# A change to a kernel

A Trainium2 kernel in raw Bass. Each change is traced through the code before it is run; then its result is given, and at the end why.

## The inputs

The reference program's inputs, by name, type and shape:

~~~text
L0_attn_x: float32 [1, 2048, 128]
L0_attn_Wq: float32 [128, 128]
L0_attn_Wk: float32 [128, 128]
L0_attn_Wv: float32 [128, 128]
L0_attn_Wqkv: float32 [384, 128]
L0_attn_bqkv: float32 [384]
L0_attn_Wop: float32 [32, 128]
L0_attn_W2: float32 [1, 32]
L0_attn_b2: float32 [1]
L0_ffn_Wqkv: float32 [6, 128, 3072]
L0_ffn_q_scale: float32 [6, 64]
L0_ffn_k_scale: float32 [6, 64]
L0_ffn_Wo: float32 [6, 1024, 128]
L0_ffn_ln_g: float32 [6, 128]
L0_ffn_ln_b: float32 [6, 128]
L0_ffn_W1: float32 [6, 128, 682]
L0_ffn_b1: float32 [6, 682]
L0_ffn_W2: float32 [6, 341, 128]
L0_ffn_b2: float32 [6, 128]
~~~

## The kernel

This version passes the check below. Parts that the changes do not touch are left out, as marked.

~~~python
from contextlib import ExitStack
import concourse.bass as bass
from concourse import mybir
F32 = mybir.dt.float32
I32 = mybir.dt.int32
BF16 = mybir.dt.bfloat16
ALU = mybir.AluOpType
ACT = mybir.ActivationFunctionType
AX = mybir.AxisListType.X
P = 128
L = 2048
D = 128
HALF = D // 2
TILES = L // P
DEPTH = 6
HEADS = 16
DH = 64
PAIRS = HEADS // 2
INNER = HEADS * DH
WIN = 32
# ... lines 21 to 28 left out
PAD = WIN
EPS = 1e-5
QK_SCALE = 8.0
NEG = -1e30
MAGIC = float(0x5F3759DF)
ROOT_SCALE = 13.337610077832958
# ... lines 35 to 41 stand in the diff
GD = D // GH
LEARNED = 32
WINDOWS = (32.0, 64.0, 128.0, 256.0)
BIG = 1e18
class Step:
    def __init__(self, s, block):
        self.s, self.block = s, block
    def on(self, lag):
        return 0 <= self.s - lag < UNITS
    def unit(self, lag):
        return self.s - lag
    def tiles(self, u):
        return self.block * UNITS + min(max(u + 1, 0), UNITS)
    def duo_on(self, lag):
        return (self.s - lag) % 2 == 0 and 0 <= (self.s - lag) // 2 < DUOS
    def duo(self, lag):
        return (self.s - lag) // 2
    def duos(self, d):
        return self.block * DUOS + min(max(d + 1, 0), DUOS)
    def roots(self, s):
        full = self.block * (UNITS + 3)
        return full + (max(s + 1, 0) if s < UNITS else UNITS + min((s - UNITS) // 2 + 1, 3))
# ... lines 64 to 77 left out
def wait(eng, sem, value):
    if value > 0:
        eng.wait_ge(sem, value)
# ... lines 81 to 83 left out
def build(nc, x, fWqkv, fqs, fks, fWo, fg, fb, fW1, fb1, fW2, fb2,
# ... lines 85 to 89 left out
    with ctx:
        def sb(name, shape, dt=F32):
            return ctx.enter_context(nc.sbuf_tensor(name, shape, dt))
        def sem(name):
            return ctx.enter_context(nc.semaphore(name))
        x_res = sb("x_res", [P, TILES, D])
        stream = sb("stream", [P, PAD + L + 2])
        spare = sb("spare", [P, P], BF16)
        rope = sb("rope", [P, TILES, 4 * DH])
        qk_gain = sb("qk_gain", [P, DEPTH, 4 * DH])
# ... lines 100 to 109 left out
        w_qk = sb("w_qk", [P, 2, 2 * INNER])
# ... lines 111 to 116 left out
        ARENA = 30400
        arena = sb("arena", [P, ARENA])
        used = [0]
        def carve(n):
            a = arena[:, used[0]:used[0] + n]
            used[0] += n
            assert used[0] <= ARENA, used[0]
            return a
# ... lines 125 to 129 left out
        zeroed = used[0]
        stage0 = used[0]
        raw = [carve(INNER) for _ in range(2)]
        square = [carve(INNER) for _ in range(2)]
        swapped = skewed(INNER)
        used[0] += 2
        rot = [[carve(INNER) for _ in range(2)] for _ in range(2)]
# ... lines 137 to 142 stand in the diff
        gelu = carve(HCH * W2T).rearrange("p (c t) -> p c t", c=HCH)
        hid = carve(HCH * W2T).rearrange("p (c t) -> p c t", c=HCH)
        small0 = used[0]
# ... lines 146 to 154 left out
        small1 = used[0]
        table = [skewed(4 * DH) for _ in range(3)]
        f_wv, f_wo, f_wvt = carve(INNER), carve(INNER), carve(INNER)
        rows_in, rows_out = rot[1][0], rot[1][1]
        xn_late, xn_t_late = rows_in[:, 0:W2T], rows_out[:, 0:W2T]
        gelu_late = rows_in[:, W2T:W2T + HCH * W2T].rearrange("p (c t) -> p c t", c=HCH)
# ... lines 161 to 168 stand in the diff
        g_v = carve(L).rearrange("p (t d) -> p t d", d=D)
        g_dist = carve(L)
        g_s = [[carve(L) for _ in range(2)] for _ in range(2)]
        g_pt = [carve(L) for _ in range(GH)]
        g_mask = [[carve(L) for _ in range(2)],
                  [w_vo[:, 1].rearrange("p h n -> p (h n)"), w_qk[:, 1, :]]]
        g_relu, g_in = g_pt[0], g_pt[1]
# ... lines 176 to 188 left out
        G_UNITS = TILES * GH // 2
        g_chunks, g_groups = [], []
        for n in range(G_UNITS):
            keys = L - n // 2 * P
            widths = [min(512, keys - c) for c in range(0, keys, 512)]
            first = len(g_chunks) and g_chunks[-1][-1][0] + 1
            g_chunks.append([(first + c, c, w) for c, w in enumerate(widths)])
            first = len(g_groups) and g_groups[-1][-1][0] + 1
# ... lines 197 to 206 stand in the diff
        S = ctx.enter_context(nc.psum_tensor("ps_s", [P, 1024], F32))
        H = [ctx.enter_context(nc.psum_tensor(f"ps_h{n}", [P, 512], F32)) for n in range(2)]
        def s_bank(k, e):
            return (A, S)[k % 2][:, e * 512:e * 512 + 512]
        def t_bank(gidx):
            return (T[0], T[1], H[1][:])[gidx % 3]
        def start_bank(g):
            return (T[0], T[1], S[:, 0:512], S[:, 512:1024])[g]
        def post_banks(g):
            return ((T[0], T[1]), (A[:, 0:512], A[:, 512:1024]), (T[0], T[1]), (H[0][:], H[1][:]))[g]
        def ln_bank(n, g):
            return (A[:, 0:512], A[:, 512:1024], T[0], T[1])[g] if n == 1 else start_bank(g)
        def late_bank(d, c):
            return (S[:, 0:512], S[:, 512:1024])[c % 2] if d == LATE + 1 else H[c % 2][:]
        def query_bank(g):
            return (S[:, 0:512], S[:, 512:1024], A[:, 0:512], T[0])[g]
        def late(blk, d):
# ... lines 224 to 232 stand in the diff
            sem, "ln_stats ln_mv ln_rstd ln_norm ln_ps ln_lo".split())
        post_ps, post_add, stream_in = map(sem, "post_ps post_add stream_in".split())
        fold_in, wvt_ps, wvt_sb, vo_ps, vo_sb, bias_ps, bias_sb, w1g_done, fold_out0, fold_out1 = map(
            sem, "fold_in wvt_ps wvt_sb vo_ps vo_sb bias_ps bias_sb w1g_done fold_out0 fold_out1".split())
        fold_out = (fold_out0, fold_out1)
        (table_ready, proj_q, proj_k, raw_q, raw_k, sq_q, sq_k, t1_q, t1_k, red_q, red_k, sw_q, sw_k, add_q, add_k,
         root_step, root_done, rot_q, rot_k) = map(
            sem, ("table_ready proj_q proj_k raw_q raw_k sq_q sq_k t1_q t1_k red_q red_k sw_q sw_k add_q add_k "
                  "root_step root_done rot_q rot_k").split())
        (qt_ps, qt_sb, kt_ps, kt_sb, halo, scores_ps, max_done, sub_done, exp_done, sum_done, rsum_done, prob_done) = map(
            sem, ("qt_ps qt_sb kt_ps kt_sb halo scores_ps max_done sub_done exp_done sum_done rsum_done "
                  "prob_done").split())
        (primed, masked) = map(sem, "primed masked".split())
        (xw_ps, xw_sb, pt_sb, mean_ps, mean_a, mean_t) = map(
            sem, "xw_ps xw_sb pt_sb mean_ps mean_a mean_t".split())
        (mix_ps, y1_ps, res1, cen_ps, var_done, xn_done, xnt_ps, xnt_sb, h_ps, gelu_done, hid_done, y2_ps, res2) = map(
            sem, "mix_ps y1_ps res1 cen_ps var_done xn_done xnt_ps xnt_sb h_ps gelu_done hid_done y2_ps res2".split())
        (g_qin, g_qin_sb, g_relu_sb, g_q_ps, g_k_ps, g_q_sb, g_k_sb, g_v_ps, g_v_sb) = map(
            sem, "g_qin g_qin_sb g_relu_sb g_q_ps g_k_ps g_q_sb g_k_sb g_v_ps g_v_sb".split())
        g_w2_done, g_hps, g_hsb, g_zps, g_zc, g_thr_done = map(
            sem, "g_w2_done g_hps g_hsb g_zps g_zc g_thr_done".split())
        g_sps, g_msk, g_smx, g_nmx, g_exp = map(sem, "g_sps g_msk g_smx g_nmx g_exp".split())
        g_tps, g_pt_sb, g_ops, g_otsb, g_ops2, g_rsd, g_upd = map(
            sem, "g_tps g_pt_sb g_ops g_otsb g_ops2 g_rsd g_upd".split())
        CONST_DMAS, GAIN_DMAS, LATE_DMAS = 4, 7, 15
        G_DMAS = 7 + GH
# ... lines 259 to 269 stand in the diff
                             fWo[layer].rearrange("(c p) n -> p c n", p=P)).then_inc(fold_in, 16)
            def load_w1(layer):
                sp.dma_start(w_1[:, layer % 2, :], fW1[layer]).then_inc(w1_in, 16)
            def load_w2(layer, landed):
                sp.dma_start(w_2[:, layer % 2, :].rearrange("p (c n) -> p c n", c=HCH), fW2[layer]).then_inc(landed, 16)
            def load_qk(layer):
                sp.dma_start(w_qk[:, layer % 2, :], fWqkv[layer][:, 0:2 * INNER]).then_inc(w_in, 16)
                load_w2(layer, w_in)
# ... lines 278 to 302 stand in the diff
                    sp.dma_start(b1_in[0:CHUNK[c], :, c, e],
                                 fb1[:, e * HID + c * P:e * HID + c * P + CHUNK[c]].rearrange("l k -> k l"),
                                 allow_slow_non_contiguous=True)\
                      .then_inc(late_in, 16)
            load_w2(0, late_in)
            def shift_rows(st):
                u = st.unit(0)
                here, above = x_win[u % 3], x_win[(u - 1) % 3]
                sp.wait_ge(xw_sb, st.tiles(u))
                wait(sp, mean_ps, st.tiles(u - 3))
                sp.dma_start(here[WIN:P, 0, :], here[0:P - WIN, 1, :]).then_inc(shifted[u % 3], 16)
                sp.dma_start(here[0:WIN, 0, :], above[P - WIN:P, 1, :]).then_inc(shifted[u % 3], 16)
            def store_folded(layer):
                sp.wait_ge(vo_sb, 2 * layer + 2)
                sp.wait_ge(w1g_done, layer + 1)
                sp.dma_start(vo_scr[layer], w_vo[:, layer % 2].rearrange("p h n -> p (h n)"))\
                  .then_inc(fold_out[layer % 2], 16)
                sp.dma_start(w1_scr[layer], w_1[:, layer % 2, :]).then_inc(fold_out[layer % 2], 16)
            def first_stack(st):
# ... lines 322 to 325 left out
                if u == 5:
                    store_folded(0)
                    sp.wait_ge(vo_ps, 2)
# ... lines 329 to 332 left out
                if layer < DEPTH and layer >= 2 and t == 8:
                    sp.wait_ge(y2_ps, (layer - 1) * TILES // 2)
                    sp.wait_ge(fold_out[layer % 2], 32 * (layer // 2))
                    load_w1(layer)
                    load_qk(layer)
                if layer < DEPTH and t == 14:
                    store_folded(layer)
                    if layer + 1 < DEPTH:
                        sp.wait_ge(vo_ps, 2 * layer + 2)
                        load_fold(layer + 1)
            def second_stack(st):
# ... lines 344 to 348 left out
                if 2 <= layer < DEPTH and t == 8:
                    sp.wait_ge(y2_ps, DUOS + (layer - 1) * TILES // 2)
# ... lines 351 to 353 left out
            for n in range(2):
                sp.wait_ge(fold_out[n], 32 * DEPTH // 2)
            sp.wait_ge(red_k, UNITS)
            sp.wait_ge(add_k, UNITS)
            for dst, src in ((g_dist, c_dist), (g_w[:, 0:D], aWqT), (g_w[:, D:4 * D], aWqkvT),
# ... lines 359 to 362 left out
                sp.dma_start(dst, src).then_inc(g_win, 16)
            load_qk(0)
            load_folded(0)
            sp.wait_ge(g_nmx, G_UNITS)
# ... lines 367 to 369 left out
            for g in range(4):
                sp.wait_ge(post_add, 4 + g + 1)
                sp.dma_start(out[0].rearrange("(t p) d -> p t d", p=P)[:, 4 * g:4 * g + 4, :],
                             x_res[:, 4 * g:4 * g + 4, :]).then_inc(out_done, 16)
            sp.wait_ge(out_done, 4 * 16)
        @block.gpsimd
        def _(pool):
            pool.memset(half_pow[:], -0.5).then_inc(misc_done, 1)
            def layer_norm_rstd(part):
                n, t0, t1 = LN_PARTS[part]
                pool.wait_ge(ln_mv, part + 1)
                pool.tensor_scalar(rstd[:, t0:t1], mv[:, t0:t1, 1], EPS, None, ALU.add).then_inc(ln_rstd, 1)
                pool.wait_ge(ln_rstd, 2 * part + 1)
                pool.tensor_tensor(rstd[:, t0:t1], rstd[:, t0:t1], half_pow[:, t0:t1], ALU.pow).then_inc(ln_rstd, 1)
            def make_table(st, u):
                wait(pool, t1_k, st.tiles(u - 3))
                wait(pool, sw_k, st.tiles(u - 3))
                if st.block == 0 and u == 4:
                    pool.wait_ge(late_in, 16 * LATE_DMAS)
                pool.tensor_tensor(table[u % 3], rope[:, u % TILES, :], qk_gain[:, u // TILES, :], ALU.mult)\
                    .then_inc(table_ready, 1)
            def body(st):
                def swap_halves(u, n, raw_s, sw_s):
# ... lines 393 to 395 left out
                    pool.tensor_tensor(swapped.rearrange("p (c d) -> p c d", d=DH),
                                       raw[n].rearrange("p (c d) -> p c d", d=DH),
                                       tab.unsqueeze(1).to_broadcast([P, HEADS, DH]), ALU.mult).then_inc(sw_s, 1)
# ... lines 399 to 403 left out
                def normalise(u, n, add_s, rot_s):
# ... lines 405 to 407 left out
                    pool.tensor_tensor(r, r, rn[u % 2][:, n * HEADS:(n + 1) * HEADS].unsqueeze(2)
                                       .to_broadcast([P, HEADS, DH]), ALU.mult).then_inc(rot_s, 1)
                u = st.unit(0)
                if st.on(0):
# ... lines 412 to 419 left out
                    if u + 2 < UNITS:
                        make_table(st, u + 2)
            def zero_blocks():
                pool.memset(arena[:, 0:zeroed], 0.0).then_inc(zero_done, 1)
# ... lines 424 to 440 stand in the diff
            def layer_norm_stats(part):
                n, t0, t1 = LN_PARTS[part]
                for t in range(t0, t1):
                    last = dve.bn_stats(stats[:, t, :], x_res[:, t, :])
                last.then_inc(ln_stats, 1)
                dve.wait_ge(ln_stats, part + 1)
                for t in range(t0, t1):
                    last = dve.bn_aggr(mv[:, t, :], stats[:, t, :])
                last.then_inc(ln_mv, 1)
            def layer_norm(part):
                n, t0, t1 = LN_PARTS[part]
                dve.wait_ge(ln_rstd, 2 * part + 2)
                dve.wait_ge(ln_mv, part + 1)
                for t in range(t0, t1):
                    done = dve.tensor_scalar(ln_tile(n, t), x_res[:, t, :], mv[:, t, 0:1],
                                             rstd[:, t:t + 1], ALU.subtract, ALU.mult)
                    if t % 4 == 3:
                        done.then_inc(ln_norm, 1)
            def post(n, g):
                dve.wait_ge(post_ps, 4 * n + g + 1)
                for h, bank in enumerate(post_banks(g)):
                    dst = x_res[:, 4 * g:4 * g + 4, h * HALF:(h + 1) * HALF]
# ... lines 463 to 468 stand in the diff
                a, b = (0 if st.on(1) else 2 * HEADS), (2 * HEADS + 2 if st.duo_on(7) else 2 * HEADS)
# ... lines 470 to 487 left out
                if st.on(1):
                    dve.wait_ge(red_q, st.tiles(s))
# ... lines 490 to 502 left out
            def body(st):
                s3 = S[:].rearrange("p (h k) -> p h k", k=SLOTS)
                def first_part(u, n, raw_s, turned, t1_s):
# ... lines 506 to 509 left out
                    dve.tensor_tensor(rot[n][u % 2].rearrange("p (h d) -> p h d", d=DH),
                                      A[:].rearrange("p (h d) -> p h d", d=DH),
                                      tab.unsqueeze(1).to_broadcast([P, HEADS, DH]), ALU.mult).then_inc(t1_s, 1)
                def sums(u, n, sq_s, red_s):
                    dve.wait_ge(sq_s, st.tiles(u))
                    dve.tensor_reduce(ss[:, n * HEADS:(n + 1) * HEADS], square[n].rearrange("p (h d) -> p h d", d=DH),
                                      AX, ALU.add).then_inc(red_s, 1)
# ... lines 517 to 522 left out
                u, even = st.unit(0), st.s % 2 == 0
                if even and st.duo_on(8):
# ... lines 525 to 530 stand in the diff
                    dve.tensor_reduce(smax, s3, AX, ALU.max).then_inc(max_done, 1)
                if st.on(2):
# ... lines 533 to 551 left out
                    dve.transpose(prob_t, prob).then_inc(pt_sb, 1)
# ... lines 553 to 564 stand in the diff
                    if st.on(2):
                        softmax(v)
# ... lines 567 to 571 left out
                if not even and st.duo_on(5):
                    d = st.duo(5)
                    c0 = duo_col(d)
# ... lines 575 to 577 left out
                    dve.tensor_tensor(hi, H[1][HALF:P, 0:W2T], hi, ALU.add).then_inc(res1, 1)
# ... lines 579 to 584 left out
                if even and st.duo_on(8):
                    d = st.duo(8)
                    c0, b = duo_col(d), duo_layer(d)
# ... lines 588 to 593 left out
            def tail(blk):
# ... lines 595 to 604 left out
                def first_residual(d):
                    c0 = duo_col(d)
# ... lines 607 to 609 left out
                    dve.tensor_tensor(hi, H[1][HALF:P, 0:W2T], hi, ALU.add).then_inc(res1, 1)
                def second_residual(d):
                    c0 = duo_col(d)
# ... lines 613 to 638 left out
                def stats_of(part, g):
                    if blk == 0:
                        dve.wait_ge(post_add, g + 1)
                        layer_norm_stats(part)
                def norm_of(part):
                    if blk == 0:
                        layer_norm(part)
                hidden(LATE, 1)
                hidden(LATE, 2)
                row_roots(LATE + 1)
# ... lines 649 to 676 stand in the diff
                dve.wait_ge(bias_ps, layer + 1)
                hb = TT[:, 0:HCH * 2].rearrange("p (c e) -> p c e", c=HCH)
# ... lines 679 to 683 left out
                dve.tensor_scalar(w_1[:, layer % 2, :], w_1[:, layer % 2, :], ln_g[:, layer:layer + 1], None,
                                  ALU.mult).then_inc(w1g_done, 1)
# ... lines 686 to 697 stand in the diff
                cols = slice(g * 512, (g + 1) * 512)
                dve.wait_ge(g_k_ps, g + 1)
                dve.tensor_scalar(g_k[:, cols], (S[:, 512:1024], A[:, 512:1024])[g % 2], g_bqk[:, 1:2], None, ALU.add)\
                   .then_inc(g_k_sb, 1)
            def values(g):
                dve.wait_ge(g_v_ps, g + 1)
                dve.tensor_tensor(g_v[:, 4 * g:4 * g + 4, :],
                                  T[g % 2].rearrange("p (t d) -> p t d", d=D),
# ... lines 706 to 709 left out
                   .then_inc(g_relu_sb, 1)
# ... lines 711 to 717 stand in the diff
            dve.tensor_scalar(g_w2, g_w2, g_w[:, 4 * D + LEARNED:4 * D + LEARNED + 1], None, ALU.mult)\
# ... lines 719 to 723 left out
            dve.tensor_scalar(g_dx.rearrange("p (g k) -> p g k", g=GH),
                              H[0][:, 0:TILES].rearrange("p (k g) -> p g k", g=GH), g_b2, None, ALU.add)\
# ... lines 726 to 737 left out
            def update(t):
# ... lines 739 to 742 left out
                for h in range(GH):
                    c = slice(h * GD, (h + 1) * GD)
                    last = dve.scalar_tensor_tensor(x_res[:, t, c], H[0][:, W2T + h * GD:W2T + (h + 1) * GD],
                                                    g_rs[:, GH * b + h:GH * b + h + 1], x_res[:, t, c],
# ... lines 747 to 756 stand in the diff
                dve.tensor_scalar(g_mask[n % 2][e][:, 0:keys], g_dist[:, 0:keys], g_thr[:, t, h:h + 1], -BIG,
                                  ALU.is_gt, ALU.mult).then_inc(g_msk, 1)
            def masked_scores(n):
                b = n % 2
                last = len(g_chunks[n]) - 1
                dve.wait_ge(g_msk, 2 * n + 2)
                if n >= 2:
                    dve.wait_ge(g_tps, g_groups[n - 2][-1][0] + 1)
                for k, c, w in g_chunks[n]:
                    for e in range(2):
                        cols = slice(c * 512, c * 512 + w)
                        dve.wait_ge(g_sps, 2 * k + e + 1)
                        dve.tensor_tensor_reduce(g_s[b][e][:, cols], s_bank(k, e)[:, 0:w], g_mask[b][e][:, cols],
                                                 2.0 / float(L) ** 0.5, -3.0e38, ALU.add, ALU.max,
                                                 g_mx[:, b, e, c:c + 1]).then_inc(g_smx, 1)
# ... lines 772 to 775 left out
                dve.wait_ge(g_smx, 2 * g_chunks[n][-1][0] + 2)
# ... lines 777 to 788 left out
            dve.wait_ge(fold_out[1], 32 * DEPTH // 2)
            for n in range(G_UNITS + 4):
# ... lines 791 to 803 stand in the diff
                    act.wait_ge(h_ps, HCH * st.duos(d - 1) + c + 1)
# ... lines 805 to 807 left out
                def keep_raw(u, n, proj_s, sw_s, sq_s, raw_s):
# ... lines 809 to 812 left out
                    src = A[:].rearrange("p (c h d) -> p c h d", h=2, d=DH // 2)
# ... lines 814 to 820 left out
                def queries(v, n):
                    act.wait_ge(qt_ps, 2 * st.tiles(v) - 1 + n)
                    wait(act, scores_ps, st.tiles(v - 1))
                    act.activation(q_t[:, n * 512:(n + 1) * 512], T[n], ACT.Copy).then_inc(qt_sb, 1)
                def keep_stream(u):
                    act.wait_ge(xw_ps, st.tiles(u))
                    wait(act, mean_ps, st.tiles(u - 3))
                    wait(act, shifted[(u + 1) % 3], 32 * shifts(st.block, u - 2))
                    if u == 0:
                        act.wait_ge(zero_done, st.block + 1)
                    act.activation(x_win[u % 3][:, 1, :], H[0][:, W2T:W2T + D], ACT.Copy).then_inc(xw_sb, 1)
# ... lines 832 to 852 left out
                if st.on(0):
                    keep_raw(u, 0, proj_q, sw_q, sq_q, raw_q)
                if folded_at(st):
# ... lines 856 to 861 stand in the diff
                if not even and st.duo_on(7):
# ... lines 863 to 867 left out
                    act.activation(xn_t, H[0][:, 0:W2T], ACT.Copy).then_inc(xnt_sb, 1)
# ... lines 869 to 892 left out
                if st.on(1):
                    v = u - 1
                    act.wait_ge(zero_done, st.block + 1)
                    wait(act, scores_ps, st.tiles(v - 2))
                    wait(act, halo, st.tiles(v - 2))
                    for n in range(2):
                        act.wait_ge(kt_ps, 2 * st.tiles(v) - 1 + n)
                        act.activation(k_t[v % 2][:, 4 * n:4 * n + 4, WIN:WIN + P],
                                       T[n].rearrange("p (c t) -> p c t", c=4), ACT.Copy).then_inc(kt_sb, 1)
                if not even and st.on(0):
# ... lines 903 to 908 stand in the diff
                    v = u - 1
                    if v == 0:
                        act.wait_ge(primed, st.block + 1)
                        act.wait_ge(const_in, 16 * CONST_DMAS)
                    wait(act, prob_done, st.tiles(v - 1))
                    act.activation(S[:].rearrange("p (h k) -> p h k", k=SLOTS),
                                   mask[:, min(v % TILES, 1), :].unsqueeze(1).to_broadcast([P, HEADS, SLOTS]),
                                   ACT.Copy).then_inc(masked, 1)
                if st.on(2):
# ... lines 918 to 921 left out
                    act.activation(here[:, 0:2], A[:].rearrange("p (w h t) -> p w h t", w=2, t=WIN),
                                   ACT.Copy).then_inc(mean_a, 1)
                    act.activation(here[:, 2:4], TT[:].rearrange("p (w h t) -> p w h t", w=2, t=WIN),
                                   ACT.Copy).then_inc(mean_t, 1)
            def fold(layer, phase):
                if phase == 0:
                    act.wait_ge(wvt_ps, layer + 1)
                    wait(act, vo_ps, 2 * layer)
                    act.activation(f_wvt, TT[:], ACT.Copy).then_inc(wvt_sb, 1)
                elif phase < 3:
                    here = w_vo[:, layer % 2].rearrange("p (e c) n -> p e c n", e=2)
                    half = PAIRS // 2
                    act.wait_ge(vo_ps, 2 * layer + phase)
                    wait(act, fold_out[layer % 2], 32 * (layer // 2))
# ... lines 936 to 946 stand in the diff
            def query_input(g):
                act.wait_ge(g_qin, g + 1)
                act.activation(g_in[:, g * 512:(g + 1) * 512], query_bank(g), ACT.Copy).then_inc(g_qin_sb, 1)
            def tail(blk):
                def hidden(d, c):
# ... lines 952 to 956 left out
                    act.activation(late_sets[d][2][0:k, c, :], here[0:k, W2T:2 * W2T], ACT.Gelu,
                                   bias=b1[0:k, DEPTH - 1, c, 1:2]).then_inc(gelu_done, 1)
# ... lines 959 to 973 left out
                def turned_rows(d):
                    act.wait_ge(xnt_ps, late(blk, d))
                    act.activation(late_sets[d][1], late_bank(d, 1)[:, 0:W2T], ACT.Copy).then_inc(xnt_sb, 1)
# ... lines 977 to 988 left out
                hidden(LATE + 2, 1)
# ... lines 990 to 995 stand in the diff
            act.wait_ge(g_win, 16 * G_DMAS)
            def queries(g):
                act.wait_ge(g_q_ps, g + 1)
                act.activation(g_q[:, g * 512:(g + 1) * 512], (S[:, 0:512], A[:, 0:512])[g % 2], ACT.Identity,
# ... lines 1000 to 1009 left out
            act.activation(g_h, H[1][:], ACT.Copy).then_inc(g_hsb, 1)
# ... lines 1011 to 1014 left out
            for n in range(G_UNITS + 2):
                if n >= 3 and n % 2 == 1:
# ... lines 1017 to 1019 left out
                    act.activation(g_ot, H[0][:, 0:P], ACT.Copy).then_inc(g_otsb, 1)
                if 1 <= n <= G_UNITS:
                    t, pair = (n - 1) // 2, (n - 1) % 2
                    wait(act, g_ops, t)
                    for gidx, e, c, w in g_groups[n - 1]:
                        act.wait_ge(g_tps, gidx + 1)
                        act.activation(g_pt[2 * pair + e][:, c * 512:c * 512 + w], t_bank(gidx)[:, 0:w], ACT.Copy)\
                           .then_inc(g_pt_sb, 1)
                if n < G_UNITS:
# ... lines 1029 to 1032 left out
                    for e in range(2):
                        h = n % 2 * 2 + e
# ... lines 1035 to 1041 stand in the diff
        def _(pe):
            def ln_transposes(n, g):
                pe.wait_ge(ln_norm, 4 * n + g + 1)
                for k in range(4):
                    last = pe.transpose(ln_bank(n, g)[:, k * P:(k + 1) * P], ln_tile(n, 4 * g + k), ident[:])
                last.then_inc(ln_ps, 1)
            def turn_over(bank, n):
                for _ in range(n):
                    pe.matmul(bank, spare[:], spare[:].unsqueeze(1).to_broadcast([P, 4, P]), start=True, stop=True)
            def post(n, g):
                pe.wait_ge(res2, n * DUOS + DUOS - TILES // 2 + 2 * g + 2)
# ... lines 1053 to 1058 left out
                for k in range(4):
                    c0 = PAD + (4 * g + k) * P
# ... lines 1061 to 1065 left out
            def fold(layer, phase):
# ... lines 1067 to 1081 left out
                else:
                    pe.wait_ge(w1_in, 16 * (layer + 1))
                    if layer == 0:
                        pe.wait_ge(const_in, 16 * CONST_DMAS)
# ... lines 1086 to 1098 left out
            def body(st):
# ... lines 1100 to 1104 left out
                def project(u, part, sem_out):
                    c0 = PAD + u % TILES * P
                    for n in range(2):
                        off = part * INNER + n * 512
                        last = pe.matmul(A[:, n * 512:(n + 1) * 512], stream[:, c0:c0 + P],
                                         w_qk[:, u // TILES % 2, off:off + 512], start=True, stop=True)
                    last.then_inc(sem_out, 1)
                def means(v):
                    src = prob_t.rearrange("p (h k t) -> p k h t", h=HEADS, k=2)
                    for k in range(2):
                        for w in range(WINS):
                            r = slice(w * WIN, (w + 1) * WIN)
                            dst = (A, TT)[w // 2][:, w % 2 * 512:(w % 2 + 1) * 512]
                            last = pe.matmul(dst, x_win[v % 3][r, k, :], src[r, k], start=(k == 0), stop=(k == 1))
# ... lines 1119 to 1123 left out
                                         start=(h == 0), stop=(h == HEADS - 1))
                    return last
# ... lines 1126 to 1133 stand in the diff
                    k = CHUNK[c]
                    if c:
# ... lines 1136 to 1145 left out
                if st.on(0):
                    if u % TILES == 0:
                        if st.block == 0 and u == 0:
                            pe.wait_ge(w0_in, 16)
                            pe.wait_ge(stream_in, 1)
                        else:
                            pe.wait_ge(w_in, weights_in(st.block, u // TILES))
                    if u >= TILES:
                        pe.wait_ge(res2, st.duos(u // 2 - TILES // 2))
                    elif u % 4 == 0:
                        pe.wait_ge(start_lo, 4 * st.block + u // 4 + 1)
                        pe.wait_ge(start_hi, 4 * st.block + u // 4 + 1)
# ... lines 1158 to 1163 stand in the diff
                        fold(*folded)
# ... lines 1165 to 1192 left out
                if st.on(1):
                    v = u - 1
                    if v == 0:
                        pe.wait_ge(start_lo, 4 * st.block + 4)
                        pe.wait_ge(start_hi, 4 * st.block + 4)
# ... lines 1198 to 1201 left out
                    pe.wait_ge(rot_q, st.tiles(v))
# ... lines 1203 to 1211 stand in the diff
                    wait(pe, hid_done, HCH * st.duos(d - 1))
                    wait(pe, xw_sb, st.tiles(u - 1))
                    if d == 0 and st.block == 0:
                        pe.wait_ge(center_done, 1)
                    for j in range(2):
                        c0 = duo_col(d) + j * P
                        last = pe.matmul(H[0][:, j * P:(j + 1) * P], stream[:, c0:c0 + P], center[:],
                                         start=True, stop=True)
                    last.then_inc(cen_ps, 1)
# ... lines 1221 to 1226 stand in the diff
                        pe.wait_ge(xw_sb, st.tiles(u))
                    if st.block == 0:
# ... lines 1229 to 1238 left out
                if even and st.duo_on(8):
# ... lines 1240 to 1244 left out
                    if st.block == 0 and d == 0:
                        pe.wait_ge(late_in, 16 * LATE_DMAS)
# ... lines 1247 to 1252 left out
                if st.on(2):
# ... lines 1254 to 1256 left out
                    pe.wait_ge(shifted[v % 3], 32 * shifts(st.block, v))
# ... lines 1258 to 1278 left out
            def query_product(g):
                if g == 0:
                    pe.wait_ge(g_win, 16 * G_DMAS)
# ... lines 1282 to 1294 left out
            def tail(blk):
                b = DEPTH - 1
                def centred(d):
                    pe.wait_ge(res1, late(blk, d))
                    for j in range(2):
                        c0 = duo_col(d) + j * P
# ... lines 1301 to 1362 left out
                if blk == 0:
                    ln_transposes(1, 0)
                    ln_transposes(1, 1)
                else:
                    turn_over(A[:, 0:512], 4)
                hidden(LATE + 2, 2)
                if blk == 0:
# ... lines 1370 to 1379 stand in the diff
            post(0, 3)
            pe.wait_ge(post_add, 3)
            ln_transposes(1, 2)
            query_product(2)
            turn_over(T[1], 8)
            ln_transposes(1, 3)
# ... lines 1386 to 1416 left out
            def scores(n, chunk):
                k, c, w = chunk
                t = n // 2
                wait(pe, g_smx, 2 * (k - 1))
# ... lines 1421 to 1425 left out
            def transpose_group(n, group):
                gidx, e, c, w = group
                pe.wait_ge(g_exp, 2 * n + e + 1)
                wait(pe, g_pt_sb, gidx - 2)
# ... lines 1430 to 1433 left out
            def attend(t):
                pe.wait_ge(g_pt_sb, g_groups[2 * t + 1][-1][0] + 1)
                pe.wait_ge(g_zc, 1)
                wait(pe, g_upd, t)
# ... lines 1438 to 1445 left out
            for n in range(G_UNITS + 4):
                groups = g_groups[n - 1] if 1 <= n <= G_UNITS else []
                here = g_chunks[min(n, G_UNITS - 1)][-1][0] + 1
                ahead = min(g_chunks[n - 1][-1][0] + 3 if n else 2, len(stream_of_chunks)) if n < G_UNITS else issued
                while issued < ahead:
                    scores(*stream_of_chunks[issued])
# ... lines 1452 to 1457 stand in the diff
                    wait(pe, g_upd, t)
# ... lines 1459 to 1464 left out
                        issued += 1
# ... lines 1466 to 1475 stand in the diff
            post(1, 3)
def constants():
    import numpy as np
    half = np.arange(0, DH, 2, dtype=np.float32)
    inv_freq = (1.0 / np.power(np.float32(10000.0), half / np.float32(DH))).astype(np.float32)
# ... lines 1481 to 1486 left out
    rope = np.concatenate([cos * scale, cos * scale, -sin * scale, sin * scale], 1) * QK_SCALE
    rope_k = np.concatenate([cos / scale, cos / scale, -sin / scale, sin / scale], 1)
    rope = np.concatenate([rope, rope_k], 1).astype(np.float32).reshape(TILES, P, 4 * DH).transpose(1, 0, 2)
# ... lines 1490 to 1522 left out
~~~

## The check

Each version is built for the chip and then run in the instruction-level simulator with its race detector on. The run must end, and the outputs must be finite and agree with the reference within bounds. A version can fail by a data race, a semaphore race, a deadlock, NaN or inf, wrong values, a read of memory that it has not written, or a refusal by the build. The simulator fills memory that was never written with NaN and refuses most reads of bytes that still belong to an earlier tile. The race detector takes semaphore waits and drains, with what follows from them, as order. Queue order serves between TensorE's matmuls and transposes, except in the row-tile case below; on another engine it does not order a compute instruction's write after an earlier compute instruction's read, whatever the distance. It also counts as data races, when nothing orders them, two engines on one PSUM bank and 32-partition quadrant, reads included; two matmuls from different row tiles of one tiling mode into one bank and quadrant; and two Pool instructions in which different Q7 cores both read or both write the same 16 partitions, the cores being counted from each operand's start partition. A wait on an engine's compute instruction covers its earlier compute instructions. Most reads of SBUF or PSUM bytes last written under another tensor's name are refused, padding included.

## Change 1, to the kernel above

~~~diff
--- before.py
+++ after.py
@@ -35,7 +35,7 @@
 ROOT_A, ROOT_B = -4.242983285433979, 5.267728268699376
 ROOT_C, ROOT_D = -0.9037228865329221, 1.7074410403605584
 FOLD_STEP = 9
-LN_PARTS = ((0, 0, 16), (1, 0, 8), (1, 8, 12), (1, 12, 16), (2, 0, 4), (2, 4, 8), (2, 8, 12), (2, 12, 16))
+LN_PARTS = ((0, 0, 4), (0, 4, 8), (0, 8, 16), (1, 0, 8), (1, 8, 12), (1, 12, 16), (2, 0, 4), (2, 4, 8), (2, 8, 12), (2, 12, 16))
 STEPS = UNITS + 2
 LATE = DUOS - 3
 GH = 4
@@ -137,6 +137,7 @@
         q_t = carve(INNER)
         prob = carve(HEADS * SLOTS)
         prob_t = carve(INNER)
+        rows0 = used[0]
         g_t = [carve(HEADS * W2T).rearrange("p (h j t) -> p h j t", h=HEADS, j=2) for _ in range(2)]
         xn = carve(W2T)
         xn_t = carve(W2T)
@@ -161,8 +162,6 @@
         hid_late = rows_out[:, W2T:W2T + HCH * W2T].rearrange("p (c t) -> p c t", c=HCH)
         late_sets = {LATE: (xn, xn_t, gelu, hid), LATE + 1: (xn_late, xn_t_late, gelu_late, hid_late),
                      LATE + 2: (xn, xn_t, gelu, hid)}
-        used[0] = stage0
-        ln_scratch = carve(TILES * D)
         used[0] = 0
         g_q = carve(L)
         g_k = carve(L)
@@ -197,10 +196,12 @@
             g_groups.append([(first + e * len(widths) + c, e, c, w) for e in range(2) for c, w in enumerate(widths)])
         ln_between = arena[:, 2 * L:3 * L]
         def ln_tile(n, t):
-            if n == 2:
-                c0 = (3 - t // 4) * 512 + t % 4 * D
-                return g_dist[:, c0:c0 + D]
-            return (ln_scratch, ln_between)[n][:, t * D:(t + 1) * D]
+            if n == 0:
+                return arena[:, rows0 + t * D:rows0 + (t + 1) * D]
+            if n == 1:
+                return ln_between[:, t * D:(t + 1) * D]
+            c0 = 3 * 512 + t % 4 * D
+            return g_pt[t // 4][:, c0:c0 + D]
         A = ctx.enter_context(nc.psum_tensor("ps_a", [P, 1024], F32))
         TT = ctx.enter_context(nc.psum_tensor("ps_t", [P, 1024], F32))
         T = [TT[:, n * 512:(n + 1) * 512] for n in range(2)]
@@ -224,9 +225,10 @@
             return blk * DUOS + d + 1
         def late_roots(blk, d):
             return blk * (UNITS + 3) + UNITS + d - LATE + 1
-        (const_in, gain_in, late_in, id_in, x_in, w0_in, w1_in, w_in, g_win, zero_done, misc_done, center_done, out_done) = map(
-            sem, "const_in gain_in late_in id_in x_in w0_in w1_in w_in g_win zero_done misc_done center_done out_done".split())
+        (const_in, gain_in, late_in, id_in, w0_in, wk_in, rope_in, w1_in, w_in, g_win, zero_done, misc_done, center_done, out_done) = map(
+            sem, "const_in gain_in late_in id_in w0_in wk_in rope_in w1_in w_in g_win zero_done misc_done center_done out_done".split())
         shifted = [sem(f"shifted{n}") for n in range(3)]
+        x_in = [sem(f"x_in{n}") for n in range(4)]
         spare_done = sem("spare_done")
         start_lo, start_hi = map(sem, "start_lo start_hi".split())
         (ln_stats, ln_mv, ln_rstd, ln_norm, ln_ps, ln_lo) = map(
@@ -259,11 +261,20 @@
         def weights_in(block, layer):
             return 16 * 2 * layer if block == 0 else 16 * (2 * (DEPTH - 1) + 8 + 4 * max(layer - 1, 0))
         block = ctx.enter_context(nc.Block())
+        def load_gain(eng, l0, l1, landed):
+            gain = qk_gain[:].rearrange("p l (a h d) -> p l a h d", a=4, h=2)
+            for a, src in ((0, fqs), (2, fks)):
+                row = src.rearrange("l (h d) -> l h d", h=2)
+                eng.dma_start(qk_gain[:, l0:l1, a * DH:(a + 1) * DH], src[l0:l1].partition_broadcast(P))\
+                   .then_inc(landed, 16)
+                for h in range(2):
+                    eng.dma_start(gain[:, l0:l1, a + 1, h, :], row[l0:l1, 1 - h, :].partition_broadcast(P))\
+                       .then_inc(landed, 16)
         @block.sync
         def _(sp):
-            for t0 in range(0, TILES, 4):
-                sp.dma_start(x_res[:, t0:t0 + 4, :],
-                             x[0].rearrange("(t p) d -> p t d", p=P)[:, t0:t0 + 4, :]).then_inc(x_in, 16)
+            def load_x(g):
+                sp.dma_start(x_res[:, 4 * g:4 * g + 4, :],
+                             x[0].rearrange("(t p) d -> p t d", p=P)[:, 4 * g:4 * g + 4, :]).then_inc(x_in[g], 16)
             def load_fold(layer):
                 sp.dma_start(f_wv, fWqkv[layer][:, 2 * INNER:3 * INNER]).then_inc(fold_in, 16)
                 sp.dma_start(f_wo.rearrange("p (c n) -> p c n", c=PAIRS),
@@ -278,25 +289,21 @@
             def load_folded(layer):
                 sp.dma_start(w_vo[:, layer % 2].rearrange("p h n -> p (h n)"), vo_scr[layer]).then_inc(w_in, 16)
                 sp.dma_start(w_1[:, layer % 2, :], w1_scr[layer]).then_inc(w_in, 16)
-            def load_gain(l0, l1, landed):
-                gain = qk_gain[:].rearrange("p l (a h d) -> p l a h d", a=4, h=2)
-                for a, src in ((0, fqs), (2, fks)):
-                    row = src.rearrange("l (h d) -> l h d", h=2)
-                    sp.dma_start(qk_gain[:, l0:l1, a * DH:(a + 1) * DH], src[l0:l1].partition_broadcast(P))\
-                      .then_inc(landed, 16)
-                    for h in range(2):
-                        sp.dma_start(gain[:, l0:l1, a + 1, h, :], row[l0:l1, 1 - h, :].partition_broadcast(P))\
-                          .then_inc(landed, 16)
+            load_x(0)
             sp.dma_start(ident[:], c_ident).then_inc(id_in, 16)
-            sp.dma_start(w_qk[:, 0, :], fWqkv[0][:, 0:2 * INNER]).then_inc(w0_in, 16)
-            sp.dma_start(rope[:, 0:4, :], c_rope[:, 0:4, :]).then_inc(gain_in, 16)
-            load_gain(0, 1, gain_in)
+            sp.dma_start(w_qk[:, 0, 0:INNER], fWqkv[0][:, 0:INNER]).then_inc(w0_in, 16)
+            sp.dma_start(rope[:, 0:1, :], c_rope[:, 0:1, :]).then_inc(gain_in, 16)
+            load_x(1)
+            sp.dma_start(w_qk[:, 0, INNER:2 * INNER], fWqkv[0][:, INNER:2 * INNER]).then_inc(wk_in, 16)
+            load_x(2)
+            load_x(3)
+            sp.dma_start(rope[:, 1:4, :], c_rope[:, 1:4, :]).then_inc(rope_in, 16)
             for dst, src in ((mask[:], c_mask[:, 0:2, :]), (decay[:], c_decay), (ln_g[:], fg), (ln_b[:], fb)):
                 sp.dma_start(dst, src).then_inc(const_in, 16)
             load_fold(0)
             load_w1(0)
             sp.dma_start(rope[:, 4:TILES, :], c_rope[:, 4:TILES, :]).then_inc(late_in, 16)
-            load_gain(1, DEPTH, late_in)
+            load_gain(sp, 1, DEPTH, late_in)
             sp.dma_start(b2_col[:], fb2).then_inc(late_in, 16)
             for c in range(HCH):
                 for e in range(2):
@@ -424,17 +431,21 @@
             zero_blocks()
             pool.wait_ge(misc_done, 1)
             layer_norm_rstd(0)
+            layer_norm_rstd(1)
             pool.wait_ge(gain_in, 16 * GAIN_DMAS)
-            for u in range(2):
-                make_table(Step(0, 0), u)
+            make_table(Step(0, 0), 0)
+            layer_norm_rstd(2)
+            pool.wait_ge(rope_in, 16)
+            make_table(Step(0, 0), 1)
             steps(0, body)
             pool.wait_ge(halo, UNITS)
-            for part in range(1, 8):
+            for part in range(3, 9):
                 layer_norm_rstd(part)
-            pool.wait_ge(g_upd, TILES)
+            pool.wait_ge(g_smx, 2 * g_chunks[-1][-1][0] + 2)
             zero_blocks()
             for u in range(2):
                 make_table(Step(0, 1), u)
+            layer_norm_rstd(9)
             steps(1, body)
         @block.vector
         def _(dve):
@@ -463,6 +474,10 @@
                     last = dve.scalar_tensor_tensor(dst, bank[:, 0:4 * HALF].rearrange("p (t d) -> p t d", t=4),
                                                     0.5, dst, ALU.mult, ALU.add)
                 last.then_inc(post_add, 1)
+            def start(blk, g):
+                c0 = PAD + g * 512
+                dve.wait_ge(ln_ps, 8 * blk + g + 1)
+                dve.tensor_copy(stream[HALF:P, c0 + 1:c0 + 513], start_bank(g)[HALF:P, :]).then_inc(start_hi, 1)
             root_steps = [0]
             def roots(st):
                 s = st.unit(1)
@@ -525,6 +540,9 @@
                     hidden(st.duo(8), 1)
                 if st.on(1) or st.duo_on(7):
                     roots(st)
+                if u == 1:
+                    for g in range(1, 4):
+                        start(st.block, g)
                 if st.on(2):
                     v = u - 2
                     dve.wait_ge(scores_ps, st.tiles(v))
@@ -553,12 +571,16 @@
                 if st.on(0):
                     first_part(u, 0, raw_q, qt_ps, t1_q)
                 if even:
-                    if st.on(0):
+                    if u == 0:
+                        layer_norm((2, 9)[st.block])
+                    elif st.on(0):
                         sums(u, 0, sq_q, red_q)
                     if st.on(2):
                         softmax(v)
                     if st.on(0):
                         first_part(u, 1, raw_k, kt_ps, t1_k)
+                    if u == 0:
+                        sums(u, 0, sq_q, red_q)
                     if st.on(2):
                         turn(v)
                 else:
@@ -649,28 +671,23 @@
                 second_residual(LATE)
                 post(blk, 0)
                 post(blk, 1)
-                stats_of(1, 1)
+                stats_of(3, 1)
                 hidden(LATE + 1, 0)
                 hidden(LATE + 1, 1)
                 first_residual(LATE + 2)
                 hidden(LATE + 1, 2)
                 post(blk, 2)
                 row_roots(LATE + 2)
-                stats_of(2, 2)
+                stats_of(4, 2)
                 second_residual(LATE + 1)
-                norm_of(1)
+                norm_of(3)
                 hidden(LATE + 2, 0)
                 hidden(LATE + 2, 1)
                 hidden(LATE + 2, 2)
-                norm_of(2)
+                norm_of(4)
                 second_residual(LATE + 2)
                 post(blk, 3)
-                stats_of(3, 3)
-            def start(n, blk):
-                for g in range(4):
-                    c0 = PAD + g * 512
-                    dve.wait_ge(ln_ps, 4 * n + g + 1)
-                    dve.tensor_copy(stream[HALF:P, c0 + 1:c0 + 513], start_bank(g)[HALF:P, :]).then_inc(start_hi, 1)
+                stats_of(5, 3)
             def fold_bias(layer):
                 if layer == 0:
                     dve.wait_ge(late_in, 16 * LATE_DMAS)
@@ -686,12 +703,18 @@
             dve.memset(spare[:], 0.0).then_inc(spare_done, 1)
             dve.memset(stream[:, 0:PAD], 0.0)
             dve.memset(stream[HALF:P, PAD:PAD + 1], 0.0).then_inc(stream_in, 1)
-            dve.wait_ge(x_in, 64)
+            dve.wait_ge(x_in[0], 16)
             layer_norm_stats(0)
-            layer_norm(0)
-            start(0, 0)
             dve.wait_ge(id_in, 16)
             dve.tensor_scalar(center[:], ident[:], -1.0 / D, None, ALU.add).then_inc(center_done, 1)
+            layer_norm(0)
+            dve.wait_ge(x_in[1], 16)
+            layer_norm_stats(1)
+            start(0, 0)
+            layer_norm(1)
+            for g in range(2, 4):
+                dve.wait_ge(x_in[g], 16)
+            layer_norm_stats(2)
             steps(0, body)
             tail(0)
             def keys_and_values(g):
@@ -711,7 +734,7 @@
             dve.wait_ge(g_win, 16 * G_DMAS)
             keys_and_values(0)
             rectified(0)
-            layer_norm(3)
+            layer_norm(5)
             rectified(1)
             dve.tensor_reduce(g_w2, ident[:].rearrange("p (g k) -> p g k", g=GH), AX, ALU.add).then_inc(g_w2_done, 1)
             dve.wait_ge(g_w2_done, 1)
@@ -747,10 +770,10 @@
                                                     ALU.mult, ALU.add)
                 last.then_inc(g_upd, 1)
                 if t % 4 == 1 and t > 4:
-                    layer_norm(3 + t // 4)
+                    layer_norm(5 + t // 4)
                 if t % 4 == 3:
                     dve.wait_ge(g_upd, t + 1)
-                    layer_norm_stats(4 + t // 4)
+                    layer_norm_stats(6 + t // 4)
             def mask_rows(n, e):
                 t, keys = n // 2, L - n // 2 * P
                 h = n % 2 * 2 + e
@@ -791,13 +814,17 @@
                 if n < G_UNITS:
                     masked_scores(n)
                 elif n % 2 == 0:
+                    if n == G_UNITS + 2:
+                        start(1, 0)
                     update((n - 4) // 2)
-            layer_norm(7)
-            start(2, 1)
             steps(1, body)
             tail(1)
         @block.scalar
         def _(act):
+            def start(blk, g):
+                c0 = PAD + g * 512
+                act.wait_ge(ln_ps, 8 * blk + g + 1)
+                act.activation(stream[0:HALF, c0:c0 + 512], start_bank(g)[0:HALF, :], ACT.Copy).then_inc(start_lo, 1)
             def body(st):
                 def hidden(d, c):
                     k = CHUNK[c]
@@ -856,6 +883,8 @@
                     fold(*folded_at(st))
                 if even and st.on(0):
                     squared(u, 0, raw_q, red_q, sq_q)
+                if u == 0:
+                    start(st.block, 1)
                 if st.on(2):
                     act.wait_ge(sub_done, st.tiles(u - 2))
                     act.activation(S[:], S[:], ACT.Exp).then_inc(exp_done, 1)
@@ -903,6 +932,9 @@
                     squared(u, 0, raw_q, red_q, sq_q)
                 if st.on(0):
                     squared(u, 1, raw_k, red_k, sq_k)
+                if u == 0:
+                    start(st.block, 2)
+                    start(st.block, 3)
                 if not even and st.duo_on(7):
                     hidden(st.duo(7), 1)
                 if st.on(1):
@@ -936,11 +968,6 @@
                     wait(act, y1_ps, (layer - 1) * TILES // 2)
                     act.activation(here[:, :, (phase - 1) * half:phase * half, :],
                                    TT[:].rearrange("p (e c n) -> p e c n", e=2, n=D), ACT.Copy).then_inc(vo_sb, 1)
-            def start(n, blk):
-                for g in range(4):
-                    c0 = PAD + g * 512
-                    act.wait_ge(ln_ps, 4 * n + g + 1)
-                    act.activation(stream[0:HALF, c0:c0 + 512], start_bank(g)[0:HALF, :], ACT.Copy).then_inc(start_lo, 1)
             def turned(g):
                 act.wait_ge(ln_ps, 4 + g + 1)
                 act.activation(g_xt[:, g * 512:(g + 1) * 512], ln_bank(1, g), ACT.Copy).then_inc(ln_lo, 1)
@@ -990,6 +1017,7 @@
                 if blk == 0:
                     turned(1)
                 hidden(LATE + 2, 2)
+            load_gain(act, 0, 1, gain_in)
             start(0, 0)
             steps(0, body)
             tail(0)
@@ -1035,7 +1063,7 @@
                         row = g_s[n % 2][e][:, 0:L - t * P]
                         act.activation(row, row, ACT.Exp, bias=g_nm[:, n % 2, e:e + 1],
                                        accum_out=g_sum[:, GH * (t % 2) + h:GH * (t % 2) + h + 1]).then_inc(g_exp, 1)
-            start(2, 1)
+            start(1, 0)
             steps(1, body)
             tail(1)
         @block.tensor
@@ -1126,8 +1154,8 @@
                 def turn_stream(u):
                     wait(pe, xw_sb, st.tiles(u - 1))
                     if u == 0:
-                        pe.wait_ge(start_lo, 4 * st.block + 4)
-                        pe.wait_ge(start_hi, 4 * st.block + 4)
+                        pe.wait_ge(start_lo, 4 * st.block + 1)
+                        pe.wait_ge(start_hi, 4 * st.block + 1)
                     c0 = PAD + u % TILES * P
                     pe.transpose(H[0][:, W2T:W2T + D], stream[:, c0:c0 + P], ident[:]).then_inc(xw_ps, 1)
                 def hidden(d, c):
@@ -1158,6 +1186,13 @@
                     wait(pe, t1_k, st.tiles(u - 1))
                     wait(pe, mean_a, st.tiles(u - 3))
                     project(u, 0, proj_q)
+                    if u == 0:
+                        ln_transposes(2 * st.block, 1)
+                        turn_over(T[0], 8)
+                    elif u == 1:
+                        pe.wait_ge(start_lo, 4 * st.block + 4)
+                        pe.wait_ge(start_hi, 4 * st.block + 4)
+                        turn_over(T[0], 10)
                     if folded:
                         wait(pe, mean_t, st.tiles(u - 3))
                         wait(pe, kt_sb, 2 * st.tiles(u - 2))
@@ -1203,9 +1238,6 @@
                     wait(pe, mean_t, st.tiles(v - 2))
                     wait(pe, kt_sb, 2 * st.tiles(v - 1))
                     transposes(rot[0][v % 2], qt_ps)
-                if st.on(0):
-                    pe.wait_ge(t1_q, st.tiles(u))
-                    project(u, 1, proj_k)
                 if even and st.duo_on(6):
                     d = st.duo(6)
                     pe.wait_ge(res1, st.duos(d))
@@ -1221,6 +1253,15 @@
                 if even and st.on(0):
                     wait(pe, hid_done, HCH * st.duos((u - 8) // 2))
                     turn_stream(u)
+                if st.on(0):
+                    pe.wait_ge(t1_q, st.tiles(u))
+                    if st.block == 0 and u == 0:
+                        pe.wait_ge(wk_in, 16)
+                    project(u, 1, proj_k)
+                if u == 0:
+                    for g in range(2, 4):
+                        ln_transposes(2 * st.block, g)
+                    turn_over(T[0], 6)
                 if not even and st.duo_on(7):
                     pe.wait_ge(xnt_sb, st.duos(st.duo(7)))
                     if st.on(0):
@@ -1370,10 +1411,10 @@
                     query_product(0)
                     query_product(1)
                 second(LATE + 2)
+            pe.wait_ge(spare_done, 1)
+            turn_over(A[:, 0:512], 14)
             pe.wait_ge(id_in, 16)
-            pe.wait_ge(spare_done, 1)
-            for g in range(4):
-                ln_transposes(0, g)
+            ln_transposes(0, 0)
             steps(0, body)
             tail(0)
             queries_keys(0)
@@ -1452,6 +1493,10 @@
                     issued += 1
                 if n >= 3 and n % 2 == 1 and (n - 3) // 2 < TILES:
                     attend((n - 3) // 2)
+                if n == G_UNITS + 2:
+                    pe.wait_ge(g_pt_sb, g_groups[-1][-1][0] + 1)
+                    pe.wait_ge(g_smx, 2 * g_chunks[-1][-1][0] + 2)
+                    ln_transposes(2, 0)
                 if n >= 4 and n % 2 == 0:
                     t = (n - 4) // 2
                     pe.wait_ge(g_otsb, t + 1)
@@ -1466,10 +1511,7 @@
                 while issued < here:
                     scores(*stream_of_chunks[issued])
                     issued += 1
-            pe.wait_ge(g_pt_sb, g_groups[-1][-1][0] + 1)
-            pe.wait_ge(g_smx, 2 * g_chunks[-1][-1][0] + 2)
-            for g in range(4):
-                ln_transposes(2, g)
+            turn_over(A[:, 0:512], 4)
             pe.wait_ge(zero_done, 2)
             steps(1, body)
             tail(1)
~~~

### Trace

1. Hunks in order.
 - LN_PARTS goes from 8 to 10 parts: block 0 gets parts 0-2, the between-norm 3-5, block 1 6-9.
 - `rows0` is marked, `ln_scratch` goes, and `ln_tile` moves to arena `rows0` and to the tails of `g_pt`.
 - `x_in` becomes four semaphores; `wk_in` and `rope_in` are new.
 - `load_gain` moves from SP to ACT, and the loads are reordered.
 - Pool reorders rstd and tables, and its second `zero_blocks` waits on `g_smx` instead of `g_upd`.
 - `start` becomes one group per call on DVE and ACT, spread over steps 0 and 1.
 - DVE runs `layer_norm((2, 9)[st.block])` in step 0 and moves one `sums`.
 - PE spreads `ln_transposes` and adds `turn_over` fillers. It also moves `project(u, 1, proj_k)` behind the duo-6 centring and the even `turn_stream`.

2. DMA counts. `gain_in` gets 1 rope DMA from SP and 2*(1+2)=6 from ACT, so 7 = GAIN_DMAS. The only wait is for the full 112, and no partial value is used. `rope[:, 0:1]` serves table 0. `rope_in` ≥ 16 precedes table 1, and tables 2 and 3 follow on Pool. `w_qk` columns 0:1024 are under `w0_in`. Columns 1024:2048 are under `wk_in`, which PE awaits before its first k projection. Each x group has its own semaphore, and `layer_norm_stats(2)` follows waits on groups 2 and 3. The ACT queue is legal for plain DMA; the Trainium skill's DMA page lists SP and ACT as HWDGE issuers.

3. Norm counts. `ln_norm` rises by one for each group of four tiles. Part 0 gives 1, part 1 gives 2, part 2 gives 4, part 3 gives 6, parts 4 and 5 give 7 and 8, and parts 6-9 give 9-12. PE asks for `4*n+g+1`, so (2,0) asks 9 and (2,3) asks 12. `ln_ps` has eight increments before block 1, and `8*blk+g+1` asks 9 for group 0. Update t=3 runs stats 6, and t=7, 11, 15 run 7, 8, 9. Norms run at t=5, 9, 13 as parts 6, 7, 8, and part 9 comes in step 0. Pool does rstd 3-8 and then 9, so the `2*part+1` values are monotone.

4. Can startup lock? PE transposes group 0 after part 0. DVE does stats 1, then start(0,0), then norm 1, whose rstd Pool makes before waiting for gains. In step 0 PE waits for `start_lo`/`start_hi` ≥ 1, projects q, then needs `ln_norm` ≥ 2, which is already issued by DVE. ACT `start(…,1)` follows. DVE `first_part(0,0)` releases `t1_q` and precedes norm 2, so PE can project k and then transpose groups 2 and 3. ACT starts 2 and 3 come after its `squared(u, 1)`. DVE starts 1-3 come in step 1 after roots of unit 0, whose named inputs are made in step 0. PE step 1 waits for four starts after its q projection, whose `t1_k` ≥ 1 came from DVE step 0. No cycle appears in the printed lines.

5. PSUM during the spread starts. Group 0 is T[0], group 1 T[1], groups 2 and 3 the halves of S. Does `turn_over(T[0], 8)` in step 0 hit a reader of T[0]? The `u % 4 == 0` branch waits for `4*block+1` on both start semaphores first, so both readers are done. Later fillers also use T[0] only, while T[1] and S wait for DVE. The mask copy into S waits for `primed`, and PE's `v == 0` branch waits for four starts. Whether `primed` follows those waits is in left-out lines 1198-1201, but it fits. ACT reads partitions 0-63 and DVE 64-127, so no quadrant is shared.

6. Stream columns. Units 0-3 read PAD to PAD+511. Group 1 writes from PAD+512 in the low half and PAD+513 in the high half. Units 4, 8 and 12 wait in their own branch, and step 1 waits for all four anyway.

7. Arena for block 0. Zeroed blocks, raw, square, swapped, rot, q_t, prob and prob_t come first, so `rows0` is the start of `g_t[0]`, 4096 columns if W2T is 256. The 2048 columns of tile rows lie inside `g_t`. ACT first writes `g_t` in step 2, after PE's means, which PE issues behind the group 3 transposes. That write is ordered.

8. Arena for block 1. `g_pt` starts at 16384, and the tiles lie in columns 1536:2048 of each. At update 5 the keys number 2048-640=1408, below 1536, so later copies do not reach them. The last wide read was attend(3) or attend(4), and `update(5)` follows PE's later products. Part 9 lands at 24064:24576, in xn/gelu territory whose first use in block 1 is several steps later.

9. Pool's earlier second zeroing. Pool waits for `2 * g_chunks[-1][-1][0] + 2`, all masked scores. Those consumed every score product of `g_q` and `g_k` (0:4096). Is `zeroed` below 4096? Two key tiles of 8*160 and three windows of 256 give 3328, if lines 125-129 hold only these. `g_v`, still used by attend(15), begins at 4096. The tables fall in `g_mask[0]` (24576:28672), also dead after the last `g_smx`. Both closures rest on estimates that the ARENA limit supports.

10. End of the loop. At n=34 PE waits for all `g_pt_sb` and `g_smx`, then transposes to T[0]. ACT has finished its copies and reaches start(1,0). DVE does start(1,0) before update(15), whose products PE issues right after. `turn_over(A…)` follows the final `g_smx`, so A is free.

11. The moved k projection. On even steps PE now waits for `hid_done` of duo (u-8)//2 before `project(u, 1)`. DVE's k `first_part` needs that projection. A cycle would need DVE's or ACT's third hidden chunk of that duo to stand behind its k work. The printed `hidden(st.duo(8), 1)` is at the head of the DVE step; the place of chunk 2 is left out. The `res1` and `xw_sb(u-1)` waits belong to the previous step and close. Centring and stream turning use H[0], not A, so A is not disturbed.

12. Moved `sums(0,0)` comes after the k `first_part`. That needs `raw_k`, and the previous-step reductions it could depend on exist, so nothing printed waits on unit 0's `red_q` in between.

13. Forecast: counts, banks and aliases close. The riskiest new access is the early zeroing of the arena, closed by the final `g_smx` wait. The residual doubt is the cycle of step 11, which no printed line shows. A pass is more likely than not.

Verdict before the run: it passes the check (chance of passing: 66 in 100).

### Result

The version failed with a data race.

~~~text
PsumBankConflict: PSUM bank conflict (core 0): PE WRITE(ps_h0) and the earlier DVE READ(ps_h0) both use PSUM bank 6, partitions 0-31, and nothing orders them: the earlier instruction is DVE instruction #2817 and engine PE is only synchronized with DVE instructions through #2812.
Prior Instruction I-11332 : DVE TensorScalarPtr out=[dt.float32@x_res_set+2016:[[2048, 128], [1, 32]]] in=[dt.float32@ps_h0_set+352:[[512, 128], [1, 32]], dt.float32@arena_set+29467:[[30400, 128], [1, 1]], dt.float32@x_res_set+2016:[[2048, 128], [1, 32]]] op0=AluOpType.mult reverse0=False op1=AluOpType.add reverse1=False apply_transpose=False is_tensor_scalar_addr=False is_scalar_tensor_tensor=True is_tensor_tensor_scan=False negate_second_output=False  update:S[g_upd]++1
Current Instruction I-43348 :  PE Matmult wait:S[start_hi]>=5 out=[dt.float32@ps_h0_set+256:[[512, 128], [1, 128]]] in=[dt.float32@ident_set:[[128, 128], [1, 128]], dt.float32@stream_set+32:[[2082, 128], [1, 128]]] start_tensor_calc=True stop_tensor_calc=True is_transpose=True tile_size=(128, 128) tile_position=(0, 0)  update:S[xw_ps]++1
~~~

## Trying a fix

The current instruction is PE's transpose in `turn_stream(0)` of block 1: it writes `ps_h0` from column 256, and its wait `start_hi>=5` is `4 * st.block + 1`. The earlier one is DVE's `scalar_tensor_tensor` in `update(15)`: `x_res` offset 2016 is 15*128+96, so tile 15, head 3, reading `ps_h0` at 352 = 256+96. The old `start(2, 1)` followed every update, so the start wait covered them. The change's `start(1, 0)` stands before `update((n - 4) // 2)` at `n == G_UNITS + 2`; its fifth `start_hi` therefore covers nothing of `update(15)`. A repair must order that last read before the transpose. `update(15)` raises `g_upd` to `TILES`; waiting for it in `turn_stream` keeps the early start and the first projection, whereas swapping the two DVE calls would undo the overlap.

~~~diff
--- before.py
+++ after.py
@@ -1157,4 +1157,5 @@
                         pe.wait_ge(start_lo, 4 * st.block + 1)
                         pe.wait_ge(start_hi, 4 * st.block + 1)
+                        wait(pe, g_upd, TILES * st.block)
                     c0 = PAD + u % TILES * P
                     pe.transpose(H[0][:, W2T:W2T + D], stream[:, c0:c0 + P], ident[:]).then_inc(xw_ps, 1)
~~~

The sixteenth `g_upd` sits on the reported DVE read, so the transpose now follows it; in block 0 the count is 0 and no wait is made. PE issues the products for `update(15)` before `steps(1, body)`, so the wait should close no cycle. ACT's later read of `H[0]` follows through `xw_ps`. The remaining risk is another access in block 1 that the old start order covered, chiefly in the reused arena; a pass is likely. Chance of passing: 83 in 100.

The patched version passed the check.

The run confirms that the order on `g_upd` closes the reported conflict and that the version passes; it was not run on a chip. The patch cures the fault: the transpose now waits for the read it could meet. It gives up that transpose's overlap with `update(15)`. Restoring Pool's `pool.wait_ge(g_upd, TILES)` should also mend it, through `zero_done`, but would put all of PE's `steps(1, body)` behind `update(15)`; that was not run.

## Why change 1 failed

A count does not order what its engine issues after that increment. Besides the start wait, at least two orders were lost: Pool's old `g_upd` wait reached PE through `pe.wait_ge(zero_done, 2)`, and `pe.wait_ge(t1_q, st.tiles(u))` stood before `turn_stream`.

A chip is open to harm too (not run). By the Trainium skill's PSUM page, two engines in one bank and quadrant at once raise a collision and can corrupt reads. The transpose can also overwrite the columns before they are read.

The trace in hindsight. Step 10 saw the start placed ahead of the last update and stopped at bank A; no step ran block 1's `turn_stream(0)` against that update. Step 9 checked the changed Pool wait only for the arena bytes that Pool zeroes or fills with tables. It did not ask which order PE had been receiving through `zero_done`. Step 11 noted that stream turning uses H[0], but of the banks asked only whether A was disturbed, and did not ask what the `t1_q` wait had ordered when it stood before `turn_stream(u)`. Step 5 checked the spread starts for their start banks alone. Step 1 is too broad on `load_gain`: only layer 0's gains move to ACT, and `load_gain(sp, 1, DEPTH, late_in)` stays on SP; this has no part in the failure.

The printed code was enough to raise the conflict: `update` reads `H[0][:, W2T + h * GD:...]`, `turn_stream` writes `H[0][:, W2T:W2T + D]`, and PE's printed waits on `g_upd`, in `attend` and near the loop's end, are `wait(pe, g_upd, t)`, which at t = 15 covers updates 0 to 14. That no wait in the left-out lines orders the pair is shown by the message. The claim in step 13 that the banks close was therefore false.

To carry over. When a signal is issued earlier, or a wait is lowered, moved or replaced, check what the waiting engine touches next, PSUM banks and other bytes alike, against the work that the old wait covered. Include orders once carried through a third engine's semaphore; any order that still arrives by another way is enough.
